# A change to a kernel

A Trainium2 kernel in raw Bass. Each change is traced through the code before it is run; then its result is given, and at the end why.

## The inputs

From the reference program:

~~~python
kernel_name = 'mk_decoder_preln_d1_seqx_r8_245d09'
~~~

The reference program's inputs, by name, type and shape:

~~~text
x: float32 [8, 256, 128]
ctx_1024: float32 [8, 512, 128]
mask_Bx1xSxS2_bf1: bool [8, 1, 256, 512]
L0_attn_Wq: float32 [128, 128]
L0_attn_Wk: float32 [128, 128]
L0_attn_Wv: float32 [128, 128]
L0_attn_Wo: float32 [128, 128]
L0_xattn_Wq: float32 [128, 128]
L0_xattn_bq: float32 [128]
L0_xattn_Wk: float32 [128, 128]
L0_xattn_bk: float32 [128]
L0_xattn_Wv: float32 [128, 128]
L0_xattn_bv: float32 [128]
L0_xattn_Wo: float32 [128, 128]
L0_xattn_bo: float32 [128]
L0_ffn_keys: float32 [16, 128]
L0_ffn_w1: float32 [16, 512, 128]
L0_ffn_b1: float32 [16, 512]
L0_ffn_w2: float32 [16, 128, 512]
L0_ffn_b2: float32 [16, 128]
L0_ffn_rw: float32 [16, 128]
L0_ffn_rb: float32 [16]
~~~

## The kernel

This version passes the check below. Parts that the changes do not touch are left out, as marked.

~~~python
from contextlib import ExitStack
import numpy as np
import concourse.bass as bass
from concourse import mybir
F32 = mybir.dt.float32
F32R = mybir.dt.float32r
BF16 = mybir.dt.bfloat16
U8 = mybir.dt.uint8
ALU = mybir.AluOpType
ACT = mybir.ActivationFunctionType
AX = mybir.AxisListType.X
P = 128
B, N, D = 8, 256, 128
M = 512
H, HD = 16, 8
TN, TM = N // P, M // P
# ... lines 17 to 19 left out
E, TOPK, FF = 16, 4, 512
FC = FF // P
CAP = B * N
SLOTS = 256
TILES = (B * N * TOPK + E * (SLOTS - 1)) // SLOTS
RW = D + 2
# ... lines 26 to 31 left out
def wait(eng, sem, value, apart=None):
    if not isinstance(value, int) or value > 0:
        eng.wait_ge(sem, value)
        if apart is not None:
            eng.sem_inc(apart, 1)
# ... lines 37 to 40 left out
    def step(self, ins):
        ins.then_inc(self.sem, 1)
        self.n += 1
    def sync(self):
        wait(self.eng, self.sem, self.base + self.n, None if isinstance(self.base, int) else self.apart)
    def link(self, ins):
        self.step(ins)
        self.sync()
# ... lines 49 to 57 left out
def decoder_block(nc, a, out):
    with ExitStack() as ctx:
# ... lines 60 to 63 left out
        X = sb("X", [P, NT, D])
# ... lines 65 to 80 left out
        rows = nc.dram_tensor("rows", ((E + 1) * CAP, RW), F32, kind="Internal").ap()
# ... lines 82 to 90 left out
        ops = ps("ops", [2, N])
        bps = ps("bps", [512])
# ... lines 93 to 145 left out
        at = [0]
# ... lines 147 to 164 left out
        UQT, UKT = sS("UQT", [2, G, N], F32R), sS("UKT", [2, G, N], F32R)
# ... lines 166 to 168 left out
        UQ, UK = sS("UQ", [TN, H, 32], F32R), sS("UK", [TN, H, 32], F32R)
        GQ, GK = sS("GQ", [TN, H, 8], F32R), sS("GK", [TN, 4 * (H * 8 + 8)], F32R)
        GQT, GKT = sS("GQT", [2, N], F32R), sS("GKT", [2, 4, N], F32R)
        S_ITEMS = ("UK01", "UK23", "GK01", "GK23", "UQ01", "UQ23", "GQ")
# ... lines 173 to 185 left out
        topB, sB = arena("B")
        W1 = sB("W1", [E * FF])
        WR = 8
# ... lines 189 to 196 left out
        B1 = sB("B1", [E, FC])
        I32, U32 = mybir.dt.int32, mybir.dt.uint32
        iota_i, iota_f = sB("iota_i", [E], I32), sB("iota_f", [E])
        step_i, step_f = sB("step_i", [8], I32), sB("step_f", [8])
        first_i, first_f = sB("first_i", [E], I32), sB("first_f", [E])
        part_i, part_f = sB("part_i", [1], I32), sB("part_f", [1])
        ROW = sB("ROW", [2, TN, TOPK, RW])
        XT3 = sB("XT3", [TN * P])
        VE, R0, RT_, RSTD = (sB(n, [TN]) for n in ("VE", "R0", "RTMP", "RSTD"))
        LG = sB("LG", [TN, E])
        TOP, TOPI, TOPF = sB("TOP", [TN, 8]), sB("TOPI", [TN, 8], U32), sB("TOPF", [TN, 8])
        D4, EX4, SM, RS = sB("D4", [TN, TOPK]), sB("EX4", [TN, TOPK]), sB("SM", [TN]), sB("RS", [TN])
# ... lines 209 to 212 left out
        NEXT = sB("NEXT", [E])
        CNT, CMP, TILE_N, LOW, LOWN, END = (sB("CNT", [E]), sB("CMP", [E, 8]), sB("TILE_N", [E]), sB("LOW", [E, E]),
                                            sB("LOWN", [E, E]), sB("END", [E]))
        PAD, PAD_F = sB("PAD", [TILES, 2], I32), sB("PAD_F", [TILES, 2])
        AT_I = sB("AT_I", [TN, TOPK], I32)
# ... lines 218 to 224 stand in the diff
                nc.sbuf_tensor(f"{phase}_{name}", [P] + list(shape), dt))
        topX, sX = sub_arena("X")
        XNx = sX("XN", [NT, D])
        QX = XNx
        xnTx = sX("xnT", [NT * P])
# ... lines 230 to 236 stand in the diff
        VX = sX("VX", [2, TM, H, VW])
        M8, MT8 = sX("M8", [2, TN, M], U8), sX("MT8", [2, TM, N], U8)
        MB = sX("MB", [2, TN, M], BF16)
        KV, VST = sX("KV", [TM, D]), sX("VST", [TM, D])
        KFT = sX("KFT", [2, G, M], F32R)
        topX.close()
        ve2_rdy, lnv2_rdy, r2_rdy, hl_rdy, bo_rdy = (sem("ve2_rdy"), sem("lnv2_rdy"), sem("r2_rdy"), sem("hl_rdy"),
                                                     sem("bo_rdy"))
        wx_in, x_const = sem("wx_in"), sem("x_const")
        c_in, m_in, mt_in = ([sem(f"{n}_in{i}") for i in range(2)] for n in ("c", "m", "mt"))
        t_full, t_act, t_dve = sem("t_full"), sem("t_act"), sem("t_dve")
        k_rdy, kf_rdy, qf_rdy, q2_rdy = sem("k_rdy"), sem("kf_rdy"), sem("qf_rdy"), sem("q2_rdy")
        qmax_rdy, rec_rdy = sem("qmax_rdy"), sem("rec_rdy")
        mb_rdy, mbt_rdy, vx_rdy = sem("mb_rdy"), sem("mbt_rdy"), sem("vx_rdy")
        mx_full = [sem(f"mx_full{i}") for i in range(4)]
        turned_in = [sem(f"turned_in{i}") for i in range(2)]
        mx_rdy, e_rdy = sem("mx_rdy"), sem("e_rdy")
# ... lines 254 to 260 left out
        NR = 6
        RIN = sF("RIN", [NR, 2, RW])
# ... lines 263 to 271 left out
        rw_in, rt_const, kw_rdy = sem("rw_in"), sem("rt_const"), sem("kw_rdy")
        rt_step, ve_rdy, r0_rdy, rs_rdy, row_rdy = (sem("rt_step"), sem("ve_rdy"), sem("r0_rdy"), sem("rs_rdy"),
                                                    sem("row_rdy"))
        d4_rdy, x4_rdy, wgt_rdy, pick_rdy, idx_rdy = (sem("d4_rdy"), sem("x4_rdy"), sem("wgt_rdy"), sem("pick_rdy"),
# ... lines 276 to 278 left out
        sent = [sem(f"sent{i}") for i in range(2)]
        map_rdy, w1_in, w2_in, b2_in = sem("map_rdy"), sem("w1_in"), sem("w2_in"), sem("b2_in")
        w1_high, w1_low = sem("w1_high"), sem("w1_low")
        rin = [sem(f"rin{i}") for i in range(NR)]
        rout = [sem(f"rout{i}") for i in range(NR)]
        rows_full, x_hi, x_lo = sem("rows_full"), sem("x_hi"), sem("x_lo")
        h_full, h_rdy, y_full, y_used, y_rdy2 = sem("h_full"), sem("h_rdy"), sem("y_full"), sem("y_used"), sem("y_rdy2")
        z_in = [[sem(f"z_in{i}_{j}") for j in range(TOPK)] for i in range(4)]
# ... lines 287 to 293 left out
        PARTS = ((0, 12), (12, 16))
# ... lines 295 to 301 left out
        T_LOOP = (("s1", 0, 0), ("k3", 1, 1), ("n3", -2, 2), ("turn0", -1, 3), ("lg", -2, 4), ("q1", 1, 5),
                  ("kv0", 2, 6), ("turn1", -1, 7), ("kv1", 2, 8), ("tr", -1, 9), ("s0", 1, 10), ("proj", -1, 11),
                  ("k0", 2, 12), ("k1", 2, 13), ("q0", 2, 14), ("k2", 2, 15))
# ... lines 305 to 310 stand in the diff
        PICK_AT, CHOSEN_AT, WEIGH_AT = at_step(6, 4), at_step(5, 4), at_step(10, 6)
        STATS_AT, ROOT_AT, REFINE_AT = at_step(12, 8), at_step(13, 9), at_step(14, 10)
# ... lines 313 to 332 left out
        T_ORDER = (list(T_FIRST) + list(T_NEXT) + [(x, "t") for b in range(B) for x, _ in t_loop(b)]
                   + [(x, "t") for x in T_TAIL])
        T_AT = {x: i for i, (x, _) in enumerate(T_ORDER)}
# ... lines 336 to 338 left out
        def t_emptied(*x):
            return t_count(T_AT[x])
# ... lines 341 to 345 left out
        def normal_rows(eng, c):
            p = c % 2
            eng.wait_ge(rs_rdy, c + 1)
            wait(eng, sent[p], 16 * TN * TOPK * (c // 2))
            for tt in range(TN):
                t = TN * c + tt
                eng.tensor_scalar(ROW[:, p, tt, :, 0:D], X[:, t, :].unsqueeze(1).broadcast_to([P, TOPK, D]),
                                  bn_mv[:, t, 0:1], RSTD[:, tt:tt + 1], ALU.subtract, ALU.mult).then_inc(row_rdy, 1)
# ... lines 354 to 360 stand in the diff
        def z_count(b, g):
            return 2 * (G - 1) * b + 2 * (g + 1)
        block = ctx.enter_context(nc.Block())
        @block.sync
        def _(sp):
# ... lines 366 to 372 left out
            for e in range(E + 1):
                sp.dma_start(rows[e * CAP:(e + 1) * CAP, :].rearrange("(n p i) c -> p n (i c)", p=P, i=2),
                             blank[:, :, :].rearrange("p i c -> p (i c)").unsqueeze(1)
                             .broadcast_to([P, CAP // SLOTS, 2 * RW])).then_inc(fill_done, 16)
            sp.wait_ge(s_tfull, B * STI)
# ... lines 378 to 384 stand in the diff
            m_t = a["mask"].rearrange("b (t p) m -> b p t m", p=P)
            mT_t = a["maskT"].rearrange("b (t p) q -> b p t q", p=P)
            for c in range(2):
                sp.dma_start(CT[:, c], a["ctxT"][c]).then_inc(c_in[c], 16)
                sp.dma_start(M8[:, c], m_t[c]).then_inc(m_in[c], 16)
                sp.dma_start(MT8[:, c], mT_t[c]).then_inc(mt_in[c], 16)
# ... lines 391 to 397 stand in the diff
                sp.dma_start(W2[:, e * FC * D:(e + 1) * FC * D].rearrange("p (c d) -> p c d", c=FC), w2_t[e]
# ... lines 399 to 404 left out
            for c in range(1, B):
                p = c % 2
                if c >= 2:
                    sp.wait_ge(t_full, T_AT["kv1", c - 2] + 1)
# ... lines 409 to 417 left out
                if c in (3, 4):
                    if c == 3:
                        sp.wait_ge(hl_rdy, 2 * TB)
                    for e in range(4 * c - 12, 4 * c - 8):
# ... lines 422 to 440 stand in the diff
            for s in range(NR):
                sp.wait_ge(rout[s], used[s])
            for i, (lo, hi) in enumerate(((PE_PIECES[0][0], NT), *DVE_PIECES)):
                for j in range(TOPK):
# ... lines 445 to 452 left out
            for s in range(NR):
                sp.wait_ge(rout[s], 32 * len(range(s, TILES, NR)))
            sp.wait_ge(out_done, 16 * (len(DVE_PIECES) + 1))
        @block.gpsimd
        def _(g):
# ... lines 458 to 563 left out
            def add_bias(k):
# ... lines 565 to 568 left out
                g.tensor_tensor(X[:, lo:hi, :], X[:, lo:hi, :], bo_x[:, :].unsqueeze(1).broadcast_to([P, hi - lo, D]),
                                ALU.add).then_inc(bo_rdy, 1)
            def normal_rest(k):
                lo, hi = PARTS[k]
                g.wait_ge(ns_rdy, k + 1)
                for t in range(max(lo, 4), hi):
                    g.tensor_scalar(XNx[:, t, :], X[:, t, :], bn_mv[:, t, 0:1], ln_rs[:, t:t + 1],
                                    ALU.subtract, ALU.mult).then_inc(xg_rdy, 1)
            values(0)
            g.wait_ge(qf_rdy, 12)
            normal_rest(0)
            k_features(1)
            g.wait_ge(s_done, B)
            g.wait_ge(fill_done, 16 * (E + 1))
            ch.step(g.memset(ones[:, :], 1.0))
            ch.step(g.memset(ones_bf[:, :], 1.0))
            ch.link(g.memset(tri_bf[:, :], 1.0))
            ch.step(g.affine_select(out=tri_bf[:, :], in_=tri_bf[:, :], compare_op=ALU.is_gt, fill=0.0,
                                    base=0, pattern=[[1, P]], channel_multiplier=-1))
            ch.step(g.iota(iota_i[:, :], pattern=[[1, E]], base=0, channel_multiplier=0))
            ch.step(g.iota(step_i[:, :], pattern=[[SLOTS, 8]], base=0, channel_multiplier=0))
            ch.step(g.iota(first_i[:, :], pattern=[[CAP, E]], base=0, channel_multiplier=0))
            ch.step(g.iota(PAD[:], pattern=[[SLOTS, TILES], [1, 2]], base=TOPK * CAP, channel_multiplier=2))
# ... lines 592 to 599 left out
            def mask_q(c):
                g.wait_ge(m_in[c % 2], 16 * (c // 2 + 1))
                g.wait_ge(mx_rdy, 2 * H * (c - 1))
                g.tensor_scalar(MB[:, c % 2], M8[:, c % 2], 1.0, BIG, ALU.subtract, ALU.mult).then_inc(mb_rdy, 1)
            def refine(c):
                g.wait_ge(r0_rdy, c + 1)
                ch.link(g.tensor_tensor(RT_[:, :], R0[:, :], R0[:, :], ALU.mult))
                ch.link(g.tensor_tensor(RT_[:, :], RT_[:, :], VE[:, :], ALU.mult))
                ch.link(g.tensor_scalar(RT_[:, :], RT_[:, :], -0.5, 1.5, ALU.mult, ALU.add))
                g.tensor_tensor(RSTD[:, :], R0[:, :], RT_[:, :], ALU.mult).then_inc(rs_rdy, 1)
            def chosen(c):
                g.wait_ge(eq_rdy, c + 1)
                ch.link(g.tensor_tensor(PKH[:], EQ[:, :, 0:2, :], EQ[:, :, 2:4, :], ALU.add))
                g.tensor_tensor(PK[:], PKH[:, :, 0, :], PKH[:, :, 1, :], ALU.add).then_inc(pick_rdy, 1)
            def goals(c):
                g.wait_ge(*t_emptied("tr", c + 1))
# ... lines 616 to 623 left out
            def send_ready(c):
# ... lines 625 to 628 left out
                g.iota(AT_I[:], pattern=[[1, TN], [CAP, TOPK]], base=c * TN, channel_multiplier=NT).then_inc(at_rdy, 1)
# ... lines 630 to 636 left out
            def send(c, tt):
                p = c % 2
                for j in range(TOPK):
                    g.indirect_dma_start(out=rows[:, :], out_offset=bass.IndirectOffsetOnAxis(
                        ap=IDX[:, p, tt, j:j + 1], axis=0), in_=ROW[:, p, tt, j, :], in_offset=None
                        ).then_inc(sent[p], 16)
            for b in range(B):
# ... lines 644 to 662 left out
                    send(b - 2, 0)
                if 0 < b < B - 1:
# ... lines 665 to 675 stand in the diff
                for i in range(2):
                    g.indirect_dma_start(out=picks[:, :], out_offset=bass.IndirectOffsetOnAxis(
                        ap=GOAL[:, s, i:i + 1], axis=0), in_=ROUT[:, s, i, :], in_offset=None).then_inc(rout[s], 16)
        @block.scalar
        def _(act):
# ... lines 681 to 693 left out
            def high_k(q):
                v = slice(4 * q, 4 * q + 4)
                act.activation(HIk[:, v], QKV[:, v, D:2 * D], ACT.Copy, scale=-2.0).then_inc(hi_rdy, 1)
# ... lines 697 to 712 left out
            def item_copy(b, n):
# ... lines 714 to 722 left out
                else:
                    dst = {"UK": UKT, "GK": GKT, "UQ": UQT}[S_ITEMS[n][0:2]]
# ... lines 725 to 761 left out
            def t_copy(n, c):
                src = t_bank(n, c)
                act.wait_ge(t_full, T_AT[n, c] + 1)
                if n == "nx":
                    ins = act.copy(xnTx[:, 512 * c:512 * c + 512], src)
                elif n == "n3":
                    ins = act.copy(XT3[:, :], src[:, 0:TN * P])
                elif n[0] == "k":
                    ins = act.copy(KFT[:, c % 2, int(n[1]), :], src)
                else:
                    half = 2 * int(n[1])
                    dst = QFT if n[0] == "q" else QFT2
                    ins = act.copy(dst[:, half:half + 2, :], src.rearrange("p (g n) -> p g n", g=2))
                ins.then_inc(t_act, 1)
            def weights_x(b, hs):
# ... lines 777 to 779 left out
                at = 2 * u % WR
# ... lines 781 to 795 left out
            def inverse_root(c):
                act.wait_ge(ve_rdy, c + 1)
                act.activation(R0[:, :], VE[:, :], ACT.Ln).then_inc(lnv_rdy, 1)
                act.wait_ge(lnv_rdy, c + 1)
                act.activation(R0[:, :], R0[:, :], ACT.Exp, scale=-0.5).then_inc(r0_rdy, 1)
            def pick_weights(c):
                act.wait_ge(d4_rdy, c + 1)
                act.activation(EX4[:, :, :], D4[:, :, :], ACT.Exp).then_inc(x4_rdy, 1)
# ... lines 804 to 847 left out
            for b in range(B):
                here = t_loop(b)
                for hs in range(HS):
# ... lines 851 to 859 left out
                    if b == B - 1 and hs == 13:
                        pick_weights(B - 2)
                    if b == 0 and hs == 8:
                        inverse_root_x(1)
                    if b and hs == ROOT_AT[b]:
                        inverse_root(b - 1)
# ... lines 866 to 882 stand in the diff
            def gelus(t, e):
                for c in range(FC):
                    if c == 0:
                        wait(act, y_full, t - 1)
                    if c % 2 == 0:
                        act.wait_ge(h_full, 2 * t + c // 2 + 1)
                    act.activation(HB[:, t % 2, c, :], slot[t % 2][:, c // 2, c % 2 * SLOTS:(c % 2 + 1) * SLOTS],
                                   ACT.Gelu, bias=B1[:, bass.ts(e, 1), c]).then_inc(h_rdy, 1)
            act.wait_ge(map_rdy, 1)
# ... lines 892 to 894 left out
            at = stage_high(0)
            x_high(0)
# ... lines 897 to 904 stand in the diff
                act.copy(X[:, lo:hi, :], tps[i][:, 0:(hi - lo) * D].rearrange("p (t d) -> p t d", d=D)).then_inc(z_last, 1)
        @block.tensor
        def _(pe):
# ... lines 908 to 920 left out
            def s_item(b, n):
# ... lines 922 to 927 left out
                dst = tps[n % 2]
# ... lines 929 to 999 left out
            def item(n, c):
                p, dst = c % 2, t_bank(n, c)
# ... lines 1002 to 1111 left out
            def product_x(b, g, t):
                k = b * G + g
                pe.wait_ge(e_rdy, 2 * (4 * k + 3 + t // 2))
                if t == 0:
                    if g == 0:
                        pe.wait_ge(vx_rdy, b + 1)
                    if g % 2 == 0:
                        wait(pe, xo_rdy, k // 2)
# ... lines 1120 to 1133 left out
            for b in range(B):
                product(b - 2, 2)
                product(b - 2, 3)
                for h in range(H):
# ... lines 1138 to 1143 left out
                        product(b - 1, 1)
                    for n in ITEMS_AFTER.get(h, ()):
# ... lines 1146 to 1152 stand in the diff
                        turn_back(b - 2)
                    if h == 11:
# ... lines 1155 to 1168 left out
            pe.wait_ge(y_rdy, B * H)
# ... lines 1170 to 1177 left out
            pe.wait_ge(*t_emptied("pq", 0))
            pe.wait_ge(*t_emptied("q1", 0))
            for hs in range(HS):
# ... lines 1181 to 1187 left out
                for ((n, c), _), at in zip(T_NEXT, T_NEXT_AT):
                    if at == hs:
                        item(n, c)
            pe.wait_ge(*t_emptied("q0", 1))
# ... lines 1192 to 1197 stand in the diff
                    scores_x(b, hs)
                    after = hs % 8 == 4
                    if not after:
                        product_at(b, hs)
                    for (n, c), at in here:
                        if at == hs:
                            item(n, c)
                    if after:
# ... lines 1206 to 1213 stand in the diff
                wait(pe, x_lo, t - 1)
                for i in range(2):
                    ins = pe.transpose(tps[t % 2][:, i * P:(i + 1) * P], RIN[:, s, i, 0:D], ident[:, :])
                ins.then_inc(rows_full, 1)
            def hidden(t):
                pe.wait_ge(x_lo, t + 1)
                pe.wait_ge(w1_low, t + 1)
                wait(pe, h_rdy, FC * (t - 1))
                for c in range(FC):
                    for w, x in ((W1h, xTh), (W1h, xTl), (W1l, xTh)):
                        ins = pe.matmul(slot[t % 2][:, c // 2, c % 2 * SLOTS:(c % 2 + 1) * SLOTS],
                                        w[:, t % 2, c * P:(c + 1) * P], x[:, t % 2, :],
                                        start=(w is W1h and x is xTh), stop=(w is W1l))
                    if c % 2:
# ... lines 1228 to 1234 stand in the diff
                        ins = pe.matmul(y[:, i * P:(i + 1) * P], HB[:, t % 2, c, i * P:(i + 1) * P],
# ... lines 1236 to 1257 stand in the diff
                pe.matmul(bank, ident[:, :], X[:, lo:hi, :].rearrange("p t d -> p (t d)"), start=True, stop=False)
                for j in range(TOPK):
                    pe.wait_ge(z_in[0][j], 16)
                    i = pe.matmul(bank, ident[:, :], ZT[:, j, lo:hi].rearrange("p t d -> p (t d)"),
                                  start=False, stop=(j == TOPK - 1))
                i.then_inc(pe_sum, 1)
        @block.vector
        def _(dve):
            ch = Chain(dve, dve_step)
            dve.memset(ops[:, :, :], 0.0).then_inc(o_clear, 1)
# ... lines 1268 to 1400 left out
            def maximum(c, hs):
# ... lines 1402 to 1405 left out
                for i in range(2):
                    wait(dve, mx_rdy, 2 * n + i - 1)
                    bank, full, count = max_bank(c, hs, i)
                    dve.wait_ge(full, count)
                    dve.tensor_tensor_reduce(out=junk[:, i, :], in0=bank, in1=MB[:, c % 2, t, :], scale=1.0,
                                             scalar=-3.0e38, op0=ALU.add, op1=ALU.max,
                                             accum_out=MX[:, t, h0 + i:h0 + i + 1]).then_inc(mx_rdy, 1)
            def shift(c, half):
                hs = slice(8 * half, 8 * half + 8)
                dve.wait_ge(mx_rdy, c * (2 * H) + H * (half + 1))
                dve.wait_ge(t_full, T_AT[("q0", "q1")[half], c] + 1)
# ... lines 1417 to 1419 left out
                dve.scalar_tensor_tensor(out=QF[:, :, hs, 25], in0=MX[:, :, hs], scalar=-1.0, in1=QF[:].bitcast(F32)[:, :, hs, 24],
                                         op0=ALU.mult, op1=ALU.subtract).then_inc(q2_rdy, 1)
            rch = Chain(dve, rt_step)
            def stats(c):
                dve.wait_ge(*t_emptied("proj", c))
                wait(dve, rs_rdy, c)
                for t in range(TN * c, TN * c + TN):
                    rch.step(dve.bn_stats(bn_st[:, t, :], X[:, t, :]))
                rch.sync()
                for t in range(TN * c, TN * c + TN):
                    rch.step(dve.bn_aggr(bn_mv[:, t, :], bn_st[:, t, :]))
                rch.sync()
                dve.tensor_scalar(VE[:, :], bn_mv[:, TN * c:TN * c + TN, 1], EPS, None, ALU.add).then_inc(ve_rdy, 1)
            def refine(c):
                dve.wait_ge(r0_rdy, c + 1)
                wait(dve, row_rdy, TN * c)
# ... lines 1436 to 1441 stand in the diff
                    dve.wait_ge(rt_const, 1)
                dve.wait_ge(t_full, T_AT["lg", c] + 1)
                dve.tensor_tensor(LG[:], t_bank("lg", c)[:, 0:TN * E].rearrange("p (t e) -> p t e", e=E),
                                  lc[:, :].unsqueeze(1).broadcast_to([P, TN, E]), ALU.add).then_inc(t_dve, 1)
                dve.wait_ge(*t_emptied("lg", c))
                for tt in range(TN):
                    rch.step(dve.max(TOP[:, tt, :], LG[:, tt, :]))
                rch.sync()
                for tt in range(TN):
                    rch.step(dve.max_index(TOPI[:, tt, :], TOP[:, tt, :], LG[:, tt, :]))
                dve.tensor_tensor(D4[:], TOP[:, :, 0:TOPK], TOP[:, :, 0:1].broadcast_to([P, TN, TOPK]),
                                  ALU.subtract).then_inc(d4_rdy, 1)
                rch.sync()
            def chosen(c):
                wait(dve, idx_rdy, c)
                rch.link(dve.tensor_copy(TOPF[:], TOPI[:]))
                for tt in range(TN):
                    rch.step(dve.tensor_tensor(EQ[:, tt], iota_f[:, :].unsqueeze(1).broadcast_to([P, TOPK, E]),
                                               TOPF[:, tt, 0:TOPK].unsqueeze(2).broadcast_to([P, TOPK, E]), ALU.is_equal))
                rch.sync()
                if c < B - 2:
                    dve.sem_inc(eq_rdy, 1)
                    return
                for tt in range(TN):
                    rch.step(dve.tensor_reduce(PKF[:, tt, :], EQ[:, tt].rearrange("p j e -> p e j"), AX, ALU.add))
                rch.sync()
# ... lines 1468 to 1473 stand in the diff
                                  ALU.mult).then_inc(wgt_rdy, 1)
            def place(c):
                wait(dve, idx_rdy, c)
                rch.link(dve.tensor_tensor(POSB[:], bps[:, N:N + TN * E].rearrange("p (t e) -> p t e", e=E),
                                           NEXT[:, :].unsqueeze(1).broadcast_to([P, TN, E]), ALU.add))
                dve.tensor_tensor(NEXT[:, :], bps[:, N + TN * E:N + TN * E + E], NEXT[:, :], ALU.add).then_inc(t_dve, 1)
                if c < B - 2:
                    return
                for tt in range(TN):
                    rch.step(dve.tensor_tensor(POSQ[:, tt], EQ[:, tt], POSB[:, tt].unsqueeze(1).broadcast_to([P, TOPK, E]),
                                               ALU.mult))
                rch.sync()
                rch.link(dve.tensor_reduce(POSF[:, :, :].rearrange("p t j -> p (t j)"),
# ... lines 1487 to 1513 stand in the diff
            def back_at(n, b):
                dve.wait_ge(t_full, T_AT[n, b] + 1)
                if n in ("turn0", "turn1"):
                    q = int(n[4])
                    o = t_bank(n, b).rearrange("p (t h x) -> p t h x", t=TN, x=32)
                    rq = rec[:, :, 8 * q:8 * q + 8]
                    dve.reciprocal(rq, o[:, :, :, 8]).then_inc(rec_rdy, 1)
                    dve.wait_ge(rec_rdy, 2 * b + q + 1)
                    dve.tensor_tensor(On[:, :, 64 * q:64 * q + 64].rearrange("p t (h d) -> p t h d", d=HD), o[:, :, :, 0:8],
                                      rq.unsqueeze(3).broadcast_to([P, TN, H // 2, HD]), ALU.mult).then_inc(t_dve, 1)
                elif n == "tr":
                    i = dve.tensor_copy(OnT[:, :], bps[:, 0:N])
                    if not 1 <= b <= B - 2:
                        i.then_inc(t_dve, 1)
                    else:
                        place(b - 1)
                elif n == "pl":
                    place(b)
                else:
                    xb = X[:, bass.ts(b, TN), :]
                    if b == 0:
                        dve.wait_ge(bo_rdy, len(PARTS))
                    dve.tensor_tensor(xb, bps[:, 0:N].rearrange("p (t d) -> p t d", t=TN), xb,
                                      ALU.add).then_inc(t_dve, 1)
            def stats_x(k):
# ... lines 1539 to 1546 left out
                dve.tensor_scalar(ln_sd[:, lo:hi], bn_mv[:, lo:hi, 1], EPS, None, ALU.add).then_inc(ve2_rdy, 1)
# ... lines 1548 to 1592 left out
            for b in range(B):
# ... lines 1594 to 1615 left out
                s_back_at(b - 2, 1)
                factor(b, 11)
# ... lines 1618 to 1624 stand in the diff
                excess(b, 12, 13)
                square(b, 8)
# ... lines 1627 to 1644 left out
            dve.wait_ge(f_rdy, B * H)
            for h in range(H):
# ... lines 1647 to 1653 left out
                if h == 5:
                    keys_values("kv1", 1)
                if h == 7:
                    s_back_at(B - 1, 2)
# ... lines 1658 to 1664 stand in the diff
            shift(0, 1)
            for b in range(B):
                here = t_loop(b)
                for hs in range(HS):
# ... lines 1669 to 1672 left out
                    for (n, c), at in here:
# ... lines 1674 to 1681 left out
                        elif at == hs and n == "ks":
                            dve.wait_ge(t_full, T_AT["ks", 0] + 1)
                            dve.tensor_tensor(lc[:, :], rb_b[:, :], t_bank("ks", 0)[:, 0:E], ALU.subtract).then_inc(t_dve, 1)
# ... lines 1685 to 1687 left out
                        normal_x(1)
                    if b >= 2 and hs == CHOSEN_AT[b]:
# ... lines 1690 to 1695 stand in the diff
                        refine(b - 1)
                    if b == B - 1:
                        if hs == 10:
                            normal_rows(dve, B - 2)
                        if hs == 12:
# ... lines 1701 to 1719 stand in the diff
                return e
            def x_low(t):
                dve.wait_ge(x_hi, t + 1)
                dve.tensor_tensor(xTl[:, t % 2, :], tps[t % 2][:, 0:SLOTS], xTh[:, t % 2, :].bitcast(F32),
                                  ALU.subtract).then_inc(x_lo, 1)
            def weigh_out(t, e):
                s = t % NR
                dve.wait_ge(rin[s], 16 * (t // NR + 1))
                dve.tensor_tensor(GOAL[:, s, :], RIN[:, s, :, D], PAD_F[:, t, :], ALU.min).then_inc(goal_rdy, 1)
                dve.wait_ge(y_full, t + 1)
                wait(dve, rout[s], 32 * (t // NR))
                dve.tensor_tensor(ROUT[:, s], y_bank(t)[:, 0:2 * D].rearrange("p (i d) -> p i d", i=2),
                                  B2B[:, bass.ds(e * D, D)].unsqueeze(1).broadcast_to([P, 2, D]), ALU.add).then_inc(y_used, 1)
                dve.wait_ge(y_used, t + 1)
                dve.tensor_tensor(ROUT[:, s], ROUT[:, s], RIN[:, s, :, D + 1:D + 2].broadcast_to([P, 2, D]),
                                  ALU.mult).then_inc(y_rdy2, 1)
            dve.wait_ge(map_rdy, 1)
            dve.wait_ge(pv_done, R * G * B)
            dve.wait_ge(b2_in, 16)
            at = []
            at.append(stage_low(0))
# ... lines 1741 to 1751 stand in the diff
                    i = dve.tensor_tensor(X[:, lo:hi, :], ZT[:, j, lo:hi], X[:, lo:hi, :], ALU.add)
                    if j < TOPK - 1:
# ... lines 1754 to 1780 left out
~~~

## The check

Each version is built for the chip and then run in the instruction-level simulator with its race detector on. The run must end, and the outputs must be finite and agree with the reference within bounds. A version can fail by a data race, a semaphore race, a deadlock, NaN or inf, wrong values, a read of memory that it has not written, or a refusal by the build. The simulator fills memory that was never written with NaN and refuses most reads of bytes that still belong to an earlier tile.

## Change 1, to the kernel above

~~~diff
--- before.py
+++ after.py
@@ -218,7 +218,11 @@
         TILES_MIN = B * N * TOPK // SLOTS
         TURNS = -(-TILES // 6)
         ORD_I, ORD, DONE_F, DONE_I = sB("ORD_I", [TURNS], I32), sB("ORD", [TURNS]), sB("DONE", [1]), sB("DONE_I", [1], I32)
-        PAST, PASTN, MAPF, MAPI = sB("PAST", [E]), sB("PASTN", [E]), sB("MAPF", [4]), sB("MAPI", [2], I32)
+        PAST, PASTN, MAPF = sB("PAST", [E]), sB("PASTN", [E]), sB("MAPF", [4])
+        MAPI = [sB(f"MAPI{i}", [2], I32) for i in range(2)]
+        FULL, TAKEN = sB("FULL", [E]), sB("TAKEN", [E])
+        wo_x = sB("wo_x", [D])
+        EARLY = 9
         def sub_arena(phase):
             top = ctx.enter_context(ExitStack())
             return top, lambda name, shape, dt=F32: top.enter_context(
@@ -230,7 +234,7 @@
         QFT = sX("QFT", [G, N], F32R)
         junk = sX("junk", [TN, M], BF16)
         MX = sX("MX", [TN, H])
-        wq_x, wkv_x, wo_x = sX("wq", [D]), sX("wkv", [2 * D]), sX("wo", [D])
+        wq_x, wkv_x = sX("wq", [D]), sX("wkv", [2 * D])
         bq_x, bkv_x, bo_x = sX("bq", [D]), sX("bkv", [2 * D]), sX("bo", [D])
         CT = sX("CT", [2, M])
         QF, KF = sX("QF", [TN, H, 32], F32R), sX("KF", [TM, H, 32], F32R)
@@ -305,6 +309,8 @@
         T_LAST = (("s1", 0, 0), ("n3", -2, 1), ("turn0", -1, 2), ("lg", -2, 3), ("turn1", -1, 4), ("tr", -1, 6),
                   ("proj", -1, 8), ("n3", -1, 11), ("lg", -1, 12), ("turn0", 0, 13), ("pl", -1, 14))
         T_TAIL = (("turn1", B - 1), ("tr", B - 1), ("proj", B - 1), ("n3", B - 1), ("lg", B - 1), ("pl", B - 1))
+        SEND_AT, EARLY_AT = 4, 8
+        TAIL_MID, TAIL_END = {0: ("tr",), 2: ("n3",)}, {0: ("proj",), 2: ("lg",), 3: ("pl",)}
         DVE_KINDS = ("kv0", "kv1", "turn0", "turn1", "lg", "tr", "proj", "pl", "ks", "pq")
         def at_step(usual, last):
             return (usual,) * (B - 1) + (last,)
@@ -354,7 +360,14 @@
         def plane(j):
             return picks[j * CAP:(j + 1) * CAP, :].rearrange("(p t) d -> p t d", t=NT)
         def y_bank(t):
-            return (ops[:, :, :].rearrange("p a n -> p (a n)"), bps[:, :])[t % 2]
+            return (ops[:, :, :].rearrange("p a n -> p (a n)"), bps[:, :])[0 if t < EARLY else t % 2]
+        def y_free(t):
+            return t if t < EARLY else t - 1
+        def tile_row(t):
+            return (MAPI[0], t) if t < EARLY else (MAPI[1], t - EARLY)
+        def tile_entry(t, c):
+            table, at = tile_row(t)
+            return table[at:at + 1, c:c + 1]
         cosh_rdy = sem("cosh_rdy")
         def halved(b, g):
             return g == G - 1 and b < B - 1
@@ -378,7 +391,6 @@
             sp.dma_start(wq_x[:, :], a["wqT_x"]).then_inc(wx_in, 16)
             sp.dma_start(wkv_x[:, 0:D], a["wkT_x"]).then_inc(wx_in, 16)
             sp.dma_start(wkv_x[:, D:2 * D], a["wvT_x"]).then_inc(wx_in, 16)
-            sp.dma_start(wo_x[:, :], a["woT_x"]).then_inc(wx_in, 16)
             for dst, n in ((bq_x[:, :], "bq_x"), (bkv_x[:, 0:D], "bk_x"), (bkv_x[:, D:2 * D], "bv_x"),
                            (bo_x[:, :], "bo_x")):
                 sp.dma_start(dst, a[n].partition_broadcast(P)).then_inc(wx_in, 16)
@@ -391,7 +403,7 @@
             sp.wait_ge(s_done, B)
             sp.wait_ge(fill_done, 16 * (E + 1))
             for dst, src in ((keysT[:, :], a["keysT"]), (rwT[:, :], a["rwT"]), (rb_b[:, :], a["rb"].partition_broadcast(P)),
-                             (B1[:], a["b1"])):
+                             (B1[:], a["b1"]), (wo_x[:, :], a["woT_x"])):
                 sp.dma_start(dst, src).then_inc(rw_in, 16)
             w2_t = a["w2T"].rearrange("e (c p) d -> e p c d", p=P)
             def load_w2(e):
@@ -422,19 +434,34 @@
                         load_w2(e)
             mask_halves(B - 2)
             mask_halves(B - 1)
-            sp.wait_ge(*t_emptied("proj", B - 1))
+            sp.wait_ge(mx_rdy, 2 * H * B)
+            sp.wait_ge(q2_rdy, 2 * B)
+            sp.wait_ge(bo_rdy, len(PARTS))
+            sp.wait_ge(t_full, T_AT["s1", B - 1] + 1)
+            sp.wait_ge(*t_emptied("kv1", B - 1))
             for e in range(W2_EARLY, E):
                 load_w2(e)
+            sp.wait_ge(vx_rdy, B)
+            sp.wait_ge(kf_rdy, 3 * B)
+            sp.wait_ge(map_rdy, 1)
+            for s in sent:
+                sp.wait_ge(s, 16 * TN * TOPK * (B // 2 - 1))
+            def load_tile(t):
+                s = t % NR
+                wait(sp, rout[s], 32 * (t // NR))
+                at = sp.value_load(tile_entry(t, 1), min_val=0, max_val=(E + 1) * CAP - SLOTS)
+                sp.dma_start(RIN[:, s], rows[bass.ds(at, SLOTS), :].rearrange("(p i) c -> p i c", i=2)).then_inc(rin[s], 16)
+            for t in range(NR):
+                load_tile(t)
             sp.wait_ge(pv_done, R * G * B)
             sp.dma_start(B2B[:, :], a["b2"].rearrange("e d -> (e d)").partition_broadcast(P)).then_inc(b2_in, 16)
-            sp.wait_ge(map_rdy, 1)
+            for t in range(NR, EARLY):
+                load_tile(t)
+            sp.wait_ge(map_rdy, 2)
             for s in sent:
                 sp.wait_ge(s, 16 * TN * TOPK * (B // 2))
-            for t in range(TILES):
-                s = t % NR
-                wait(sp, rout[s], 32 * (t // NR))
-                at = sp.value_load(MAPI[t:t + 1, 1:2], min_val=0, max_val=(E + 1) * CAP - SLOTS)
-                sp.dma_start(RIN[:, s], rows[bass.ds(at, SLOTS), :].rearrange("(p i) c -> p i c", i=2)).then_inc(rin[s], 16)
+            for t in range(EARLY, TILES):
+                load_tile(t)
             sp.wait_ge(done_rdy, 1)
             used = [sp.value_load(DONE_I[s:s + 1, 0:1], min_val=32 * (TILES_MIN // NR), max_val=32 * -(-TILES // NR))
                     for s in range(NR)]
@@ -665,11 +692,16 @@
                     refine(b - 1)
                     normal_rows(g, b - 1)
             send(B - 3, 1)
-            for c in (B - 2, B - 1):
+            def send_all(c):
                 send_ready(c)
                 send(c, 0)
                 send(c, 1)
+            send_all(B - 2)
+            g.wait_ge(ve_rdy, B)
+            g.tensor_scalar(R0[:, :], VE[:, :], -0.5, None, ALU.pow).then_inc(r0_rdy, 1)
             for t in range(TILES):
+                if t == SEND_AT:
+                    send_all(B - 1)
                 s = t % NR
                 g.wait_ge(goal_rdy, t + 1)
                 g.wait_ge(y_rdy2, t + 1)
@@ -866,17 +898,17 @@
                     for (n, c), at in here:
                         if at == hs and not on_vector((n, c)):
                             t_copy(n, c)
+            act.preload_act_table_set("gelu_and_others")
             out_copy_x(B - 1, 1)
-            inverse_root(B - 1)
-            t_copy("n3", B - 1)
-            pick_weights(B - 1)
-            act.preload_act_table_set("gelu_and_others")
+            def half_tanh(c):
+                act.wait_ge(d4_rdy, c + 1)
+                act.activation(EX4[:, :, :], D4[:, :, :], ACT.Tanh, scale=0.5).then_inc(x4_rdy, 1)
             def x_high(t):
                 act.wait_ge(rows_full, t + 1)
                 wait(act, h_full, 2 * (t - 1))
                 act.copy(xTh[:, t % 2, :], tps[t % 2][:, 0:SLOTS]).then_inc(x_hi, 1)
             def stage_high(t):
-                e = act.value_load(MAPI[t:t + 1, 0:1], min_val=0, max_val=E - 1)
+                e = act.value_load(tile_entry(t, 0), min_val=0, max_val=E - 1)
                 wait(act, h_full, 2 * (t - 1))
                 act.copy(W1h[:, t % 2, :], W1[:, bass.ds(e * FF, FF)]).then_inc(w1_high, 1)
                 return e
@@ -897,8 +929,14 @@
             for t in range(TILES):
                 if t + 1 < TILES:
                     x_high(t + 1)
+                    if t + 1 == EARLY:
+                        act.wait_ge(map_rdy, 2)
                     after = stage_high(t + 1)
+                if t == 3:
+                    t_copy("n3", B - 1)
                 gelus(t, at)
+                if t == 4:
+                    half_tanh(B - 1)
                 at = after
             for i, (lo, hi) in enumerate(PE_PIECES):
                 act.wait_ge(pe_sum, i + 1)
@@ -1146,7 +1184,7 @@
                         s_item(b + 1, n)
                     if b == B - 1 and h in (6, 7):
                         if h == 6:
-                            pe.wait_ge(wx_in, 16 * 8)
+                            pe.wait_ge(wx_in, 16 * 7)
                             pe.wait_ge(*s_emptied(B - 1, STI - 1))
                         item(("kv0", "kv1")[h - 6], 0)
                     if h == 8:
@@ -1192,6 +1230,7 @@
             pe.wait_ge(*t_emptied("k2", 1))
             pe.wait_ge(mx_rdy, 2 * (H - 1))
             pe.wait_ge(s_done, B)
+            pe.wait_ge(rw_in, 16 * 5)
             for b in range(B):
                 here = t_loop(b)
                 for hs in range(HS):
@@ -1206,8 +1245,6 @@
                         product_at(b, hs)
             for t in range(TM):
                 product_x(B - 1, G - 1, t)
-            for n, c in T_TAIL:
-                item(n, c)
             def rows_turn(t):
                 s = t % NR
                 pe.wait_ge(rin[s], 16 * (t // NR + 1))
@@ -1228,7 +1265,9 @@
                         ins.then_inc(h_full, 1)
             def outputs(t, e):
                 pe.wait_ge(h_rdy, FC * (t + 1))
-                wait(pe, y_used, t - 1)
+                wait(pe, y_used, y_free(t))
+                if t == EARLY:
+                    pe.wait_ge(*t_emptied("pl", B - 1))
                 y = y_bank(t)
                 for i in range(2):
                     for c in range(FC):
@@ -1236,22 +1275,28 @@
                                         W2[:, bass.ds(e * FC * D + c * D, D)], start=(c == 0), stop=(c == FC - 1))
                 ins.then_inc(y_full, 1)
             def tile_expert(t):
-                return pe.value_load(MAPI[t:t + 1, 0:1], min_val=0, max_val=E - 1)
+                return pe.value_load(tile_entry(t, 0), min_val=0, max_val=E - 1)
             pe.wait_ge(mx_rdy, 2 * H * B)
             pe.wait_ge(e_rdy, 2 * HS * B)
-            pe.wait_ge(*t_emptied("pl", B - 1))
             pe.wait_ge(map_rdy, 1)
             rows_turn(0)
             rows_turn(1)
             hidden(0)
+            item("turn1", B - 1)
             pe.wait_ge(w2_in, 16 * E)
             for t in range(TILES):
+                if t == EARLY:
+                    pe.wait_ge(map_rdy, 2)
                 e = tile_expert(t)
                 if t + 2 < TILES:
                     rows_turn(t + 2)
                 if t + 1 < TILES:
                     hidden(t + 1)
+                for n in TAIL_MID.get(t, ()):
+                    item(n, B - 1)
                 outputs(t, e)
+                for n in TAIL_END.get(t, ()):
+                    item(n, B - 1)
             pe.wait_ge(x_lo, TILES)
             for k, (lo, hi) in enumerate(PE_PIECES):
                 bank = tps[k][:, 0:(hi - lo) * D]
@@ -1436,6 +1481,11 @@
                 rch.link(dve.tensor_tensor(RT_[:, :], R0[:, :], R0[:, :], ALU.mult))
                 rch.link(dve.tensor_tensor(RT_[:, :], RT_[:, :], VE[:, :], ALU.mult))
                 rch.link(dve.tensor_scalar(RT_[:, :], RT_[:, :], -0.5, 1.5, ALU.mult, ALU.add))
+                if c == B - 1:
+                    rch.link(dve.tensor_tensor(R0[:, :], R0[:, :], RT_[:, :], ALU.mult))
+                    rch.link(dve.tensor_tensor(RT_[:, :], R0[:, :], R0[:, :], ALU.mult))
+                    rch.link(dve.tensor_tensor(RT_[:, :], RT_[:, :], VE[:, :], ALU.mult))
+                    rch.link(dve.tensor_scalar(RT_[:, :], RT_[:, :], -0.5, 1.5, ALU.mult, ALU.add))
                 dve.tensor_tensor(RSTD[:, :], R0[:, :], RT_[:, :], ALU.mult).then_inc(rs_rdy, 1)
             def choose(c):
                 if c == 0:
@@ -1468,6 +1518,11 @@
                 dve.tensor_copy(PK[:], PKF[:]).then_inc(pick_rdy, 1)
             def weigh(c):
                 dve.wait_ge(x4_rdy, c + 1)
+                if c == B - 1:
+                    rch.link(dve.tensor_scalar(D4[:, :, :], EX4[:, :, :], -1.0, 1.0, ALU.mult, ALU.add))
+                    rch.link(dve.reciprocal(D4[:, :, :], D4[:, :, :]))
+                    rch.link(dve.scalar_tensor_tensor(out=EX4[:, :, :], in0=EX4[:, :, :], scalar=1.0, in1=D4[:, :, :],
+                                                      op0=ALU.add, op1=ALU.mult))
                 rch.link(dve.tensor_reduce(SM[:, :], EX4[:, :, :], AX, ALU.add))
                 rch.link(dve.reciprocal(RS[:, :], SM[:, :]))
                 dve.tensor_tensor(ROW[:, c % 2, :, :, D + 1], EX4[:, :, :], RS[:, :].unsqueeze(2).broadcast_to([P, TN, TOPK]),
@@ -1487,27 +1542,52 @@
                                            POSQ[:].rearrange("p t j e -> p (t j) e"), AX, ALU.add))
                 wait(dve, sent[c % 2], 16 * TN * TOPK * (c // 2))
                 dve.tensor_copy(IDX[:, c % 2], POSF[:, :, :]).then_inc(idx_rdy, 1)
-            def tile_map():
-                dve.wait_ge(*t_emptied("pl", B - 1))
+            def tile_ends(n, dst):
+                rch.link(dve.tensor_tensor(LOWN[:], LOW[:], n[:, :].unsqueeze(1).broadcast_to([P, E, E]), ALU.mult))
+                rch.link(dve.tensor_reduce(dst[:, :], LOWN[:], AX, ALU.add))
+            def tile_experts(n):
+                rch.link(dve.tensor_scalar(PAST[:, :], END[:, :], part_f[:, 0:1], None, ALU.is_le))
+                rch.step(dve.tensor_tensor(PASTN[:, :], PAST[:, :], n[:, :], ALU.mult))
+                rch.link(dve.tensor_reduce(MAPF[:, 3:4], PAST[:, :], AX, ALU.add))
+                rch.step(dve.tensor_scalar(MAPF[:, 0:1], MAPF[:, 3:4], float(E - 1), None, ALU.min))
+                rch.link(dve.tensor_reduce(MAPF[:, 1:2], PASTN[:, :], AX, ALU.add))
+                rch.link(dve.tensor_tensor(MAPF[:, 2:3], part_f[:, :], MAPF[:, 1:2], ALU.subtract))
+            def tile_starts(table):
+                rch.link(dve.tensor_scalar(MAPF[:, 2:3], MAPF[:, 2:3], float(CAP // SLOTS - 1), float(SLOTS), ALU.min, ALU.mult))
+                rch.link(dve.scalar_tensor_tensor(out=MAPF[:, 1:2], in0=MAPF[:, 3:4], scalar=float(CAP),
+                                                  in1=MAPF[:, 2:3], op0=ALU.mult, op1=ALU.add))
+                dve.tensor_copy(table[:, :], MAPF[:, 0:2]).then_inc(map_rdy, 1)
+            def early_map():
                 rch.step(dve.tensor_tensor(LOW[:], iota_f[:, :].unsqueeze(2).broadcast_to([P, E, E]),
                                            iota_f[:, :].unsqueeze(1).broadcast_to([P, E, E]), ALU.is_ge))
+                rch.link(dve.scalar_tensor_tensor(out=CNT[:, :], in0=NEXT[:, :], scalar=0.5 - SLOTS, in1=first_f[:, :],
+                                                  op0=ALU.add, op1=ALU.subtract))
+                rch.link(dve.tensor_tensor(CMP[:], CNT[:, :].unsqueeze(2).broadcast_to([P, E, 8]),
+                                           step_f[:, :].unsqueeze(1).broadcast_to([P, E, 8]), ALU.is_gt))
+                rch.link(dve.tensor_reduce(FULL[:, :], CMP[:], AX, ALU.add))
+                tile_ends(FULL, END)
+                rch.link(dve.tensor_tensor(TAKEN[:, :], FULL[:, :], END[:, :], ALU.subtract))
+                rch.link(dve.tensor_scalar(TAKEN[:, :], TAKEN[:, :], float(EARLY), 0.0, ALU.add, ALU.max))
+                rch.link(dve.tensor_tensor(TAKEN[:, :], TAKEN[:, :], FULL[:, :], ALU.min))
+                tile_experts(FULL)
+                tile_starts(MAPI[0])
+            def late_map():
+                dve.wait_ge(*t_emptied("pl", B - 1))
                 rch.link(dve.tensor_tensor(CNT[:, :], NEXT[:, :], first_f[:, :], ALU.subtract))
                 rch.link(dve.tensor_tensor(CMP[:], CNT[:, :].unsqueeze(2).broadcast_to([P, E, 8]),
                                            step_f[:, :].unsqueeze(1).broadcast_to([P, E, 8]), ALU.is_gt))
                 rch.link(dve.tensor_reduce(TILE_N[:, :], CMP[:], AX, ALU.add))
-                rch.link(dve.tensor_tensor(LOWN[:], LOW[:], TILE_N[:, :].unsqueeze(1).broadcast_to([P, E, E]), ALU.mult))
-                rch.link(dve.tensor_reduce(END[:, :], LOWN[:], AX, ALU.add))
-                rch.link(dve.tensor_scalar(PAST[:, :], END[:, :], part_f[:, 0:1], None, ALU.is_le))
-                rch.step(dve.tensor_tensor(PASTN[:, :], PAST[:, :], TILE_N[:, :], ALU.mult))
-                rch.link(dve.tensor_reduce(MAPF[:, 3:4], PAST[:, :], AX, ALU.add))
-                rch.step(dve.tensor_scalar(MAPF[:, 0:1], MAPF[:, 3:4], float(E - 1), None, ALU.min))
-                rch.link(dve.tensor_reduce(MAPF[:, 1:2], PASTN[:, :], AX, ALU.add))
-                rch.link(dve.tensor_tensor(MAPF[:, 2:3], part_f[:, :], MAPF[:, 1:2], ALU.subtract))
-                rch.link(dve.tensor_scalar(MAPF[:, 2:3], MAPF[:, 2:3], float(CAP // SLOTS - 1), float(SLOTS), ALU.min, ALU.mult))
-                rch.link(dve.scalar_tensor_tensor(out=MAPF[:, 1:2], in0=MAPF[:, 3:4], scalar=float(CAP),
-                                                  in1=MAPF[:, 2:3], op0=ALU.mult, op1=ALU.add))
-                dve.tensor_copy(MAPI[:, :], MAPF[:, 0:2]).then_inc(map_rdy, 1)
-                rch.link(dve.tensor_tensor(ORD[:, :], ORD[:, :], END[:, E - 1:E].broadcast_to([P, TURNS]), ALU.is_lt))
+                rch.link(dve.tensor_tensor(TILE_N[:, :], TILE_N[:, :], TAKEN[:, :], ALU.subtract))
+                tile_ends(TILE_N, END)
+                tile_experts(TILE_N)
+                rch.link(dve.scalar_tensor_tensor(out=PAST[:, :], in0=iota_f[:, :], scalar=MAPF[:, 3:4], in1=TAKEN[:, :],
+                                                  op0=ALU.is_equal, op1=ALU.mult))
+                rch.link(dve.tensor_reduce(PASTN[:, 0:1], PAST[:, :], AX, ALU.add))
+                rch.link(dve.tensor_tensor(MAPF[:, 2:3], MAPF[:, 2:3], PASTN[:, 0:1], ALU.add))
+                tile_starts(MAPI[1])
+            def real_tiles():
+                rch.link(dve.tensor_scalar(DONE_F[:, :], END[:, E - 1:E], float(EARLY), None, ALU.add))
+                rch.link(dve.tensor_tensor(ORD[:, :], ORD[:, :], DONE_F[:, :].broadcast_to([P, TURNS]), ALU.is_lt))
                 rch.link(dve.tensor_reduce(DONE_F[:, :], ORD[:, :], AX, ALU.add))
                 rch.link(dve.tensor_scalar(DONE_F[:, :], DONE_F[:, :], 32.0, None, ALU.mult))
                 dve.tensor_copy(DONE_I[:, :], DONE_F[:, :]).then_inc(done_rdy, 1)
@@ -1618,7 +1698,7 @@
                 excess(b, 11)
                 s_back_at(b - 2, 2)
                 if b == B - 1:
-                    dve.wait_ge(wx_in, 16 * 8)
+                    dve.wait_ge(wx_in, 16 * 7)
                     keys_values("kv0", 0)
                     keys_values("kv1", 0)
                 factor(b, 12, 13)
@@ -1658,7 +1738,7 @@
                     shift(0, 0)
                 if h == 12:
                     mask_q(1)
-                    dve.wait_ge(rw_in, 16 * 4)
+                    dve.wait_ge(rw_in, 16 * 5)
                     dve.scalar_tensor_tensor(out=kw[:, :], in0=keysT[:, :], scalar=2.0, in1=rwT[:, :],
                                              op0=ALU.mult, op1=ALU.add).then_inc(kw_rdy, 1)
                     dve.tensor_tensor(ksq[:, :], keysT[:, :], keysT[:, :], ALU.mult).then_inc(kw_rdy, 1)
@@ -1690,6 +1770,8 @@
                         chosen(b - 2)
                     if b >= 2 and hs == WEIGH_AT[b]:
                         weigh(b - 2)
+                    if b == B - 1 and hs == EARLY_AT:
+                        early_map()
                     if b and hs == STATS_AT[b]:
                         stats(b - 1)
                     if b == B - 1 and hs == REFINE_AT[b]:
@@ -1701,19 +1783,8 @@
                             chosen(B - 2)
                         if hs == 13:
                             weigh(B - 2)
-            back_at("turn1", B - 1)
-            back_at("tr", B - 1)
-            back_at("proj", B - 1)
-            stats(B - 1)
-            refine(B - 1)
-            normal_rows(dve, B - 1)
-            choose(B - 1)
-            chosen(B - 1)
-            weigh(B - 1)
-            back_at("pl", B - 1)
-            tile_map()
             def stage_low(t):
-                e = dve.value_load(MAPI[t:t + 1, 0:1], min_val=0, max_val=E - 1)
+                e = dve.value_load(tile_entry(t, 0), min_val=0, max_val=E - 1)
                 dve.wait_ge(w1_high, t + 1)
                 dve.tensor_tensor(W1l[:, t % 2, :], W1[:, bass.ds(e * FF, FF)], W1h[:, t % 2, :].bitcast(F32),
                                   ALU.subtract).then_inc(w1_low, 1)
@@ -1741,11 +1812,32 @@
             x_low(0)
             x_low(1)
             at.append(stage_low(1))
+            back_at("turn1", B - 1)
             for t in range(TILES):
+                if t == 1:
+                    back_at("proj", B - 1)
+                    stats(B - 1)
+                if t == 3:
+                    choose(B - 1)
+                    chosen(B - 1)
+                if t == 4:
+                    weigh(B - 1)
+                    back_at("pl", B - 1)
+                if t == 5:
+                    late_map()
+                if t == 6:
+                    real_tiles()
                 if t + 2 < TILES:
                     x_low(t + 2)
+                    if t + 2 == EARLY:
+                        dve.wait_ge(map_rdy, 2)
                     at.append(stage_low(t + 2))
+                if t == 0:
+                    back_at("tr", B - 1)
                 weigh_out(t, at[t])
+                if t == 1:
+                    refine(B - 1)
+                    normal_rows(dve, B - 1)
             for k, (lo, hi) in enumerate(DVE_PIECES):
                 for j in range(TOPK):
                     dve.wait_ge(z_in[k + 1][j], 16)
~~~

### Trace

1. Hunks in order.
- Tables: MAPI becomes two [2] int32 tables; FULL, TAKEN and EARLY=9 are new; wo_x moves from sX to sB.
- Tail constants: SEND_AT, EARLY_AT, TAIL_MID, TAIL_END. `y_bank` stays on ops for t<9; y_free and tile_entry are new.
- sp: wo_x load moves from wx_in to rw_in; W2 and RIN loads start earlier; loads split at 6, 9 and TILES.
- gpsimd: send_all(6), a pow into R0, send_all(7) at t=4.
- act: n3 copy at t=3, Tanh after gelus(4), the last inverse_root removed.
- PE: wx_in 7, rw_in 5, tail items spread over tiles 0 to 3, pl wait moved to t=9.
- DVE: second Newton step, exp from tanh, early_map, late_map, real_tiles, tail spread over t=0 to 6.

2. Load counts. wx_in now gets three weight pieces and four biases: 7, matching `16 * 7` in both printed waits. rw_in gets keysT, rwT, rb, B1, wo_x: 5, matching `16 * 5` on DVE and PE. The opening lines of add_bias (565 to 568), which reads bo_x, are left out, so a stale wx_in count there cannot be excluded. wo_x is written after `sp.wait_ge(s_done, B)`, and PE waits for all 80 before any proj.

3. Are there always nine full tiles after chunks 0 to 5? Entries: 6·256·4 = 6144. If each of 16 experts leaves 255 over, 6144−4080 = 2064, which is more than 8 tiles, so at least 9. In b=7, `("tr", -1, 6)` calls back_at("tr",6), hence place(5); pl for chunk 6 is at 14. early_map at hs 8 sees chunks 0 to 5.

4. Map arithmetic. CNT = NEXT+0.5−256−first, compared with 0, 256 and so on: count 255 gives −0.5 (none), 256 gives 0.5 (one). END is inclusive, so FULL−END is minus the start; adding 9, max 0, min FULL gives the tiles taken, summing to 9. Late: TILE_N−TAKEN, with the expert's TAKEN added through iota==MAPF[3]; past the end MAPF[3]=16 matches nothing and adds 0, the blank region. Late rows reach 46−9=37. real_tiles adds 9 back. The values agree.

5. Does early_map read NEXT before place(5) has landed? The Trainium skill says (VectorE page) that the DRAIN does not protect a same-engine read. NEXT's write increments t_dve, and early_map has no own wait. But `("proj", -1, 8)` is visited in the loop above it; back_at waits for t_full of proj, and proj consumes OnT, whose emptied count is that same later increment. This chain orders it, provided the left-out lines 1674 to 1681 run proj at hs 8.

6. Early row loads against sends. sp waits 16·2·4·3=384 on each sent semaphore. Could chunk 6 fill sent[0] while chunk 4 is unfinished? normal_rows(6) itself waits `sent[p]` ≥ 384 before ROW is rewritten, and send 6 follows that. So 384 means chunks 0, 2 and 4 exactly; likewise chunk 5 for parity 1. Full tiles' positions all precede NEXT at chunk 5, so chunks 6 and 7 write other rows. Sends already write through `out=rows[:, :]` with no wait between them, with distinct indexed rows.

7. SBUF reuse. W2 upper experts wait on mx_rdy 256 (QFT, junk), q2_rdy 16 (MX), bo_rdy, s1 full (last QF transpose, after k3 of chunk 7) and kv1 emptied (CT, wkv, bkv). RIN adds vx_rdy, kf_rdy and map_rdy 1. The exact F layout, lines 254 to 260 and 263 to 271, is left out. ACT now sees map_rdy early; its further waits, 892 to 894, are also left out. DVE keeps `pv_done` and PE keeps mx_rdy and e_rdy.

8. PSUM. rows_turn(0) no longer waits for pl. tps are freed by x_lo and the max scores by mx_rdy. tr, proj and pl use bps, while y for t<9 is ops alone. outputs(1) waits y_used 1, outputs(8) waits 8. t=9 goes to bps with y_used 8 and pl emptied; t=10 goes to ops with y_used 9, after tile 8. ops itself is free before outputs(0), because turn1 takes the final out copy. t_bank is left out, so turn1, n3 and lg in bps are inferred.

9. Deadlock, first trips. PE: rows 0 and 1, hidden(0), turn1. DVE: turn1 back, x_low(2), stage_low(2). ACT does x_high(2) at t=1 after gelus(0), needing h_full 2 from hidden(0): met. PE at t=0: rows(2), hidden(1), tr, outputs(0), proj. DVE takes tr before weigh_out(0), so proj can go. DVE t=1: proj, stats, ve_rdy 8; gpsimd pow; after weigh_out(1), refine and rows.

10. Middle. PE t=2: rows(4), hidden(3), n3 (row_rdy 16 exists), outputs(2), lg. lg needs ACT's n3 copy at t=3; before it stand rows_full 5 and h_full 6, both issued. DVE t=3 chooses; PE does hidden(4), outputs(3), pl with pick_rdy. ACT gelus(4) needs y_full 3 and h_full 10, then Tanh; DVE t=4 weigh proceeds. gpsimd t=4 sends chunk 7 after y_rdy2 4. No cycle.

11. Late part. late_map at DVE t=5 precedes its own map_rdy 2 wait at t=7; ACT waits at t=8, PE at t=9. sp load 9 needs rout[3] 32, map 2 and sent 512, all provided before PE rows_turn(9) at t=7 must pass. t_dve order remains turn1, tr, proj, lg, pl.

12. Numerics and legality. pow reads VE in SBUF after ve_rdy 8, and R0's last reader finished by rs_rdy 7, which stats waits for. Two Newton steps reuse R0 through linked operations. exp(d)=(1+tanh(d/2))/(1−tanh(d/2)); at very negative d the absolute error is about 1e-7. D4 is overwritten only after x4_rdy. PAST and PASTN are reused after links; the map copies are followed by waits before MAPF changes.

13. Weighing: no printed line fails. The riskiest new access is the early RIN load, closed by the 384 sent waits, the nine-tile bound and map_rdy. The residual risk is hidden wx_in counts, ACT's waits and the overlays. The forecast is a pass.

Verdict before the run: it passes the check (chance of passing: 75 in 100).

### Result

The version was refused by the build.

~~~text
AssertionError: tensor_scalar on nc.gpsimd: op0=pow and op1=bypass must each be one of bypass, add, subtract, mult, max, min, is_equal, is_gt, is_ge, is_le, is_lt, the Pool engine's TENSOR_SCALAR op set (neuron-cc: NCC_IXCG966 "Instruction engine check failed (Pool)"; a bit-vector op pair is a Vector-engine-only form there, NCC_IBIR766). not_equal and the bit-vector ops run on nc.vector.tensor_scalar; divide, pow, mod and abs_max on neither engine's tensor_scalar
  line 1870, in kernel: decoder_block(nc, a, out)
  line 483, in decoder_block: @block.gpsimd
  line 701, in _: g.tensor_scalar(R0[:, :], VE[:, :], -0.5, None, ALU.pow).then_inc(r0_rdy, 1)
~~~

## Trying a fix

The build refuses `g.tensor_scalar(R0[:, :], VE[:, :], -0.5, None, ALU.pow)` (line 701): the Pool engine's tensor_scalar set has no pow, and the message excludes pow from the Vector engine's tensor_scalar too, so moving the line cures nothing. The change added it when it dropped `inverse_root(B - 1)`, whose Ln and Exp came before the gelu table preload. No other printed Pool line names an excluded op. The repair must supply a positive starting value for `refine(B - 1)` without returning those functions to ACT. The bits of VE, read as an integer, are close to a scaled logarithm: times -0.5 plus 1597463007, read back as fp32, they give 1/sqrt within about 3.5 percent. Two Newton steps leave about 5e-6, so one more is added before top-k selection.

~~~diff
--- before.py
+++ after.py
@@ -699,5 +699,7 @@
             send_all(B - 2)
             g.wait_ge(ve_rdy, B)
-            g.tensor_scalar(R0[:, :], VE[:, :], -0.5, None, ALU.pow).then_inc(r0_rdy, 1)
+            ch.link(g.tensor_copy(R0[:, :], VE[:, :].bitcast(I32)))
+            ch.link(g.tensor_scalar(R0[:, :], R0[:, :], -0.5, 1597463007.0, ALU.mult, ALU.add))
+            g.tensor_copy(R0[:, :].bitcast(I32), R0[:, :]).then_inc(r0_rdy, 1)
             for t in range(TILES):
                 if t == SEND_AT:
@@ -1482,5 +1484,5 @@
                 rch.link(dve.tensor_tensor(RT_[:, :], RT_[:, :], VE[:, :], ALU.mult))
                 rch.link(dve.tensor_scalar(RT_[:, :], RT_[:, :], -0.5, 1.5, ALU.mult, ALU.add))
-                if c == B - 1:
+                for _ in range(2 if c == B - 1 else 0):
                     rch.link(dve.tensor_tensor(R0[:, :], R0[:, :], RT_[:, :], ALU.mult))
                     rch.link(dve.tensor_tensor(RT_[:, :], R0[:, :], R0[:, :], ALU.mult))
~~~

Only mult and add remain in the Pool tensor_scalar, and `ch.link` orders the copies around it. R0 is free once `ve_rdy` reaches 8, and `r0_rdy` still rises once. Rounding the bit value to fp32 costs far less than the seed's own error, and three Newton steps remove both. New risks are the integer views in the Pool copies and the left-out chain code; the larger one is a second fault in this wide change that the refusal hid. Chance of passing: 70 in 100.

The patched version passed the check.

The run confirms that the Pool copies with integer views and the mult and add pair build, and that the outputs stay within bounds; the patched version was not run on a chip. The patch cures the fault for the check. The second hunk, a third Newton step, was not tested alone, so the need for it is not proven. It gives up the single Pool instruction for three linked ones and adds four linked Vector operations. The seed could also stand in the Vector engine's `refine`.

## Why change 1 failed

The rule comes from the build's message: both operations of a Pool tensor_scalar must belong to the set it lists. The missing second one becomes bypass, which is allowed, so `op0` alone causes the refusal. Before the change, `inverse_root(B - 1)` made R0 for the last chunk on the scalar engine, so no such instruction existed. The assertion fires while the gpsimd block is being built, so the failing run exercised no wait, count or map of the change.

On a chip. The build refuses this version, so no program exists and nothing reaches a chip.

The trace in hindsight. Step 12 went wrong. Under the words "Numerics and legality" it says "pow reads VE in SBUF after ve_rdy 8", then settles memory placement and the order of R0's reads and writes. That operands lie in SBUF answers only the rule that Pool cannot reach PSUM. Whether Pool's tensor_scalar accepts `pow` was assumed and not asked. Step 9 lists "gpsimd pow" as one link in the deadlock walk in the same way, and step 13 ranked the early RIN load as the riskiest access, passing over the one ALU operation that the change brought to this engine. Its words "no printed line fails" are false, because the refused line stands in the diff.

The printed code gave the cue. The other gpsimd tensor_scalar calls shown use subtract, mult and add, and no printed line of the earlier kernel uses `ALU.pow`, so the doubt should have stayed open. The recounted figures of steps 3, 6 and 11 hold, as does the last late row, 37, in step 4. The patched version passed with every wait and map of the change as it was.

To carry over. When a change moves a computation to gpsimd with tensor_scalar, check each ALU op against the set that the builder allows for that instruction on that engine, apart from where its operands lie. `pow` is refused there.
